# A change to a kernel

A Trainium2 kernel in raw Bass. Each change is traced through the code before it is run; then its result is given, and at the end why.

## The inputs

The reference program's inputs, by name, type and shape:

~~~text
x: float32 [1, 128, 256]
ctx_1024: float32 [1, 12544, 256]
mask_BxSxS2_bf0: bool [1, 128, 12544]
L0_xattn_Wq: float32 [256, 256]
L0_xattn_bq: float32 [256]
L0_xattn_Wk: float32 [256, 256]
L0_xattn_bk: float32 [256]
L0_xattn_Wv: float32 [256, 256]
L0_xattn_bv: float32 [256]
L0_attn_Wqvk: float32 [256, 768]
L0_attn_Wo: float32 [256, 256]
L0_ffn_w_gate: float32 [768, 256]
L0_ffn_w_up: float32 [768, 256]
L0_ffn_w_down: float32 [256, 768]
~~~

## The kernel

This version passes the check below. Parts that the changes do not touch are left out, as marked.

~~~python
import concourse.bass as bass
from concourse import mybir
from contextlib import ExitStack
H = 16
HD = 16
D = H * HD
Q = 128
SK = 12544
F = 768
P = 128
DC = D // P
KT = SK // P
T = 7
NB = KT // T
BK = T * P
HK = BK // 2
HT = H // DC
PR = H // 2
SLOTS = 3
SR = SLOTS * 2 * HD
VW = HD + 1
# ... lines 22 to 30 stand in the diff
FT = F // P
FH = F // 2
def perceiver_layer(nc: bass.Bass, x_d, ctx_d, maskn_d, maskt_d, wqn_d, wqr_d, bqn_d, bqr_d, wk_d, bk_d, wv_d, bv_d,
# ... lines 34 to 36 left out
    ALU, ACT, AX = mybir.AluOpType, mybir.ActivationFunctionType, mybir.AxisListType
# ... lines 38 to 40 left out
    with ExitStack() as stack_of_contexts:
        enter = stack_of_contexts.enter_context
        def sb(name, shape, dt=f32):
            return enter(nc.sbuf_tensor(name, shape, dt))
        def sem(name):
            return enter(nc.semaphore(name))
        early = sb("early", [P, 2 * DC * BK + 2 * BK + 2 * T * H * VW])
# ... lines 48 to 51 left out
        kf = early[:, o1:o1 + 2 * BK].rearrange("p (m k) -> p m k", m=2)
        o2 = o1 + 2 * BK
        v_new = early[:, o2:o2 + 2 * T * H * VW].rearrange("p (b t h w) -> p b t h w", b=2, t=T, h=H)
        WN = 3 * DC * F
        w_raw = early[:, 0:WN]
        late = early[:, WN:WN + 4096]
        k_hi = sb("k_hi", [P, 2, DC, BK], f32r)
        k_lo = sb("k_lo", [P, DC, BK], f32r)
        k_stack = sb("k_stack", [P, 2, PR, BK], f32r)
        ctx_parts = k_stack[:, 1, :, :].rearrange("p (b c l) k -> p b c l k", b=2, c=2)
# ... lines 62 to 68 stand in the diff
        q_pad = sb("q_pad", [P, H, Q], f32r)
        q_stack = sb("q_stack", [P, PR, 2, Q], f32r)
        wqr = sb("wqr", [P, DC * PR * SR])
# ... lines 72 to 75 left out
        wqvk = sb("wqvk", [P, DC, 3 * D])
        wo = sb("wo", [P, DC, D])
# ... lines 78 to 81 left out
        eye = sb("eye", [P, P])
        head_mask = sb("head_mask", [P, HT])
        pair_mask = sb("pair_mask", [P, 2])
# ... lines 85 to 89 left out
        zeros_b = sb("zeros_b", [P, 512], bf16)
        ones_c = sb("ones_c", [P, 1])
# ... lines 92 to 95 left out
        x1 = sb("x1", [P, D])
        x2 = sb("x2", [P, D])
        x3 = sb("x3", [P, D])
        xn = sb("xn", [P, D])
        xt = sb("xt", [P, DC, Q])
        block_max = sb("block_max", [P, 2, H])
        row_max = sb("row_max", [P, H])
        peak = sb("peak", [P, 2])
        stats = sb("stats", [P, 24])
        small = sb("small", [P, 16])
        flag_f = sb("flag_f", [P, 1])
# ... lines 107 to 116 stand in the diff
        ctx_in = sem("ctx_in")
        mask_in = [sem(f"mask_in{i}") for i in range(2)]
# ... lines 119 to 121 left out
        v_stored = [sem(f"v_stored{i}") for i in range(2)]
# ... lines 123 to 127 left out
        max_copied, run_taken = sem("max_copied"), sem("run_taken")
        k_projected, k_evacuated, v_projected, v_evacuated = (
            sem(n) for n in ("k_projected", "k_evacuated", "v_projected", "v_evacuated"))
# ... lines 131 to 133 left out
        scored, exp_done, prob_slots_free, sums_done = (
            sem(n) for n in ("scored", "exp_done", "prob_slots_free", "sums_done"))
        sqrt_asked, sqrt_done = sem("sqrt_asked"), sem("sqrt_done")
        q_ready, q_projected, q_copied, q_spread = sem("q_ready"), sem("q_projected"), sem("q_copied"), sem("q_spread")
        normed, transposed, transposed_copied = sem("normed"), sem("transposed"), sem("transposed_copied")
        flag_asked, flag_summed, flag_ready = sem("flag_asked"), sem("flag_summed"), sem("flag_ready")
        sums_copied, sums_turned = sem("sums_copied"), sem("sums_turned")
        weights_ready, weights_turned, weights_copied = sem("weights_ready"), sem("weights_turned"), sem("weights_copied")
        qk_projected, v2_projected, qk_copied, v2_copied = (
            sem(n) for n in ("qk_projected", "v2_projected", "qk_copied", "v2_copied"))
        self_scored, self_shifted, self_exp, probs_turned, probs_copied, self_attended = (
            sem(n) for n in ("self_scored", "self_shifted", "self_exp", "probs_turned", "probs_copied", "self_attended"))
        wv_ready, wv_turned, wv_copied, wo_done = sem("wv_ready"), sem("wv_turned"), sem("wv_copied"), sem("wo_done")
        peak_ready, peak_spread = sem("peak_ready"), sem("peak_spread")
        ffn_projected, gate_ready, sig_ready = sem("ffn_projected"), sem("gate_ready"), sem("sig_ready")
        o_ready, o_turned, o_copied, down_done, result_ready = (
            sem(n) for n in ("o_ready", "o_turned", "o_copied", "down_done", "result_ready"))
        dve_steps, act_steps = sem("dve_steps"), sem("act_steps")
        s_probs = middle[:, 0:H * Q].rearrange("p (h k) -> p h k", h=H)
        s_probs_t = middle[:, H * Q:2 * H * Q].rearrange("p (h q) -> p h q", h=H)
# ... lines 154 to 158 left out
        down_wt = wqr[:, 0:FT * D].rearrange("p (t o) -> p t o", t=FT)
        q2_pad = late[:, 0:H * Q].rearrange("p (h q) -> p h q", h=H)
        k2_t = late[:, H * Q:H * Q + DC * Q].rearrange("p (m k) -> p m k", m=DC)
        v2_sb = late[:, 2304:2304 + H * VW].rearrange("p (h w) -> p h w", h=H)
        sums_sb = late[:, 2688:3200]
# ... lines 164 to 166 left out
        qr = v_in[0:SR, 0:PR * Q].rearrange("p (a q) -> p a q", a=PR)
        qh = v_in[0:SR, PR * Q:2 * PR * Q].rearrange("p (a q) -> p a q", a=PR)
        hidden = late[:, 3 * F:4 * F]
        hidden_t = middle[:, 0:F].rearrange("p (t q) -> p t q", t=FT)
        block = enter(nc.Block())
        @block.sync
        def _(sp):
# ... lines 174 to 181 left out
            sp.dma_start(head_mask[:], headmask_d).then_inc(masks_in, 16)
            sp.dma_start(pair_mask[0:SR, :], pairmask_d).then_inc(masks_in, 16)
            sp.dma_start(causal[:], causal_d).then_inc(masks_in, 16)
            sp.dma_start(bk[:], bk_d).then_inc(bk_in, 16)
            sp.dma_start(wqr[:, :], wqr_d).then_inc(wqr_in, 16)
            sp.dma_start(mask_all.rearrange("p (b k) -> p b k", b=NB), maskn_d.rearrange("b p k -> p b k")).then_inc(mask_all_in, 16)
# ... lines 188 to 192 left out
            sp.dma_start(wqvk[:], wqvk_d).then_inc(attn_w_in, 16)
            sp.dma_start(wo[:], wo_d).then_inc(attn_w_in, 16)
# ... lines 195 to 198 left out
            def store(s, par):
                for m in range(DC):
                    sp.wait_ge(hi_ready, s * DC + m + 1)
# ... lines 202 to 208 stand in the diff
                store(i * 2 - 2, 0)
                load(i * 2 + 1, 1)
                store(i * 2 - 1, 1)
            def load_back(b, par):
                for m in range(DC):
                    for slot in range(SLOTS):
                        src = (k_lo_d if slot == 2 else k_hi_d)[b, m]
# ... lines 216 to 233 stand in the diff
                sp.wait_ge(lo_stored[m], 16 * NB)
            for par in range(2):
                sp.wait_ge(v_stored[par], 16 * NB // 2)
            sp.wait_ge(lo_ready, NB * DC)
            sp.wait_ge(row_max_ready, NB + 1)
            sp.dma_start(up_raw, wup_d).then_inc(ffn_w_in, 16)
            sp.dma_start(gate_raw, wgate_d).then_inc(ffn_w_in, 16)
            sp.dma_start(down_raw, wdown_d).then_inc(ffn_w_in, 16)
# ... lines 242 to 248 stand in the diff
        def _(pool):
            fills = (early[:, o2:],
# ... lines 251 to 255 left out
            nc.gpsimd.memset(zeros_b[:], 0.0).then_inc(consts_set, 1)
            pool.wait_ge(consts_set, 4)
            def split_context(s, par):
                pool.wait_ge(ctx_hi_ready, s + 1)
                nc.gpsimd.tensor_tensor(ctx_lo[:, par].rearrange("p c k -> p (c k)"), ctx_t,
                                        ctx_hi[:, par].rearrange("p c k -> p (c k)").bitcast(f32),
                                        ALU.subtract).then_inc(ctx_split, 1)
            def split(s, par, first, last=False):
# ... lines 264 to 268 left out
                if not first:
                    pool.wait_ge(max_scored, (s - 1) * H)
# ... lines 271 to 277 stand in the diff
                                            ALU.mult).then_inc(hi_ready, 1)
                    pool.wait_ge(hi_ready, s * DC + m + 1)
                    if not (first and par == 0):
                        pool.wait_ge(lo_stored[m], s * 16)
                    nc.gpsimd.tensor_tensor(k_lo[:, m, :], kf[:, m, :], k_hi[:, par, m, :].bitcast(f32),
                                            ALU.subtract).then_inc(lo_ready, 1)
# ... lines 284 to 303 stand in the diff
                split(i * 2 + 1, 1, False)
# ... lines 305 to 311 stand in the diff
                pool.dma_start(mask_w[:, b, :], maskt_d[b]).then_inc(mask_t_in[b], 16)
            with pool.Fori(1, NB // 2) as i:
                for par in range(2):
                    pool.wait_ge(mask_cast, i * 2 + par + NB - 1)
                    pool.dma_start(mask_w[:, par, :], maskt_d[i * 2 + par]).then_inc(mask_t_in[par], 16)
        @block.scalar
        def _(act):
            steps = [0]
            def link(instruction):
                steps[0] += 1
                instruction.then_inc(act_steps, 1)
                act.wait_ge(act_steps, steps[0])
            def high_context(s, par):
                act.wait_ge(ctx_in, s * 16 + 16)
                nc.scalar.copy(ctx_hi[:, par].rearrange("p c k -> p (c k)"), ctx_t).then_inc(ctx_hi_ready, 1)
            act.wait_ge(sqrt_asked, 1)
            nc.scalar.activation(small[:, 1:2], small[:, 0:1], ACT.Sqrt).then_inc(sqrt_done, 1)
# ... lines 329 to 351 stand in the diff
                    act.wait_ge(max_scored, (s - 1) * H)
# ... lines 353 to 367 stand in the diff
            evacuate(1, 1, True)
            with act.Fori(1, NB // 2 - 1) as i:
# ... lines 370 to 373 left out
            for h in VIA_ACT:
                copy_scores(NB - 1, h)
# ... lines 376 to 392 stand in the diff
            for n in range(3):
# ... lines 394 to 396 left out
            for g in range(4):
                act.wait_ge(self_shifted, g + 1)
                nc.scalar.activation(s_probs[:, 4 * g:4 * g + 4, :], s_probs[:, 4 * g:4 * g + 4, :], ACT.Exp,
                                     scale=1.0 / D ** 0.5).then_inc(self_exp, 1)
# ... lines 401 to 407 stand in the diff
            nc.scalar.activation(sig, gate_q, ACT.Sigmoid).then_inc(sig_ready, 1)
            act.wait_ge(result_ready, 1)
            act.dma_start(out_d, x3[:]).then_inc(out_stored, 16)
        @block.vector
        def _(dve):
            steps = [0]
            def link(instruction):
                steps[0] += 1
                instruction.then_inc(dve_steps, 1)
                dve.wait_ge(dve_steps, steps[0])
            def layernorm(src, nth):
                link(nc.vector.bn_stats(stats[:, 0:6], src))
                link(nc.vector.bn_aggr(stats[:, 8:10], stats[:, 0:6]))
                nc.vector.tensor_scalar(small[:, 0:1], stats[:, 9:10], 1e-5, None, ALU.add).then_inc(sqrt_asked, 1)
# ... lines 422 to 427 left out
            def copy_turned(nth, psum):
                dve.wait_ge(transposed, nth)
                nc.vector.tensor_copy(xt[:, :, :].rearrange("p c q -> p (c q)"), psum).then_inc(transposed_copied, 1)
# ... lines 431 to 442 left out
            dve.wait_ge(masks_in, 48)
            nc.vector.tensor_copy(causal_b[:], causal[:])
            dve.wait_ge(mask_all_in, 16)
            nc.vector.tensor_reduce(flag_f[:], mask_all, AX.X, ALU.max).then_inc(flag_asked, 1)
# ... lines 447 to 457 left out
            link(nc.vector.tensor_scalar(bqr[0:SR, :], bqr[0:SR, :], HD ** -0.5, None, ALU.mult))
# ... lines 459 to 483 stand in the diff
                nc.vector.tensor_tensor(row_max[:, 0:ND], row_max[:, 0:ND], block_max[:, par, 0:ND],
# ... lines 485 to 490 left out
            for tiles, at in ((run_early, ND), (run_late[:, :, :], ND + 2)):
                width = BK // 2
# ... lines 493 to 497 left out
            nc.vector.tensor_scalar(neg_max[:], row_max[:], -1.0, None, ALU.mult).then_inc(row_max_ready, 1)
            dve.wait_ge(max_rows_ready, 2)
            nc.vector.tensor_scalar(q_stack[SR:SR + 1, PR // 2:PR, :, :].rearrange("p a b q -> p (a b q)"),
                                    ps_a[SR:SR + 1, 2:4, :].rearrange("p a q -> p (a q)"), 1.0, None,
                                    ALU.mult).then_inc(max_rows_set, 1)
# ... lines 503 to 517 left out
            nc.vector.tensor_tensor(w_blocks, w_blocks, scale_b, ALU.mult).then_inc(weights_ready, 1)
            dve.wait_ge(bv_in, 16)
            link(nc.vector.tensor_tensor(x1[:], x0[:], bv[:], ALU.add))
            with dve.Fori(1, NB // 2) as i:
                for par in range(2):
                    cast_mask(par, i * 16 + 16, (i * 2 + par - 1) * UNITS)
# ... lines 524 to 539 stand in the diff
                    x3[:, m * Q:(m + 1) * Q].unsqueeze(1).to_broadcast([P, HT, Q]),
                    head_mask[:, :].unsqueeze(2).to_broadcast([P, HT, Q]), ALU.mult)
# ... lines 542 to 548 stand in the diff
                link(nc.vector.tensor_reduce(block_max[:, 0, 4 * g:4 * g + 4], scores, AX.X, ALU.max))
                nc.vector.tensor_tensor(s_probs[:, 4 * g:4 * g + 4, :], scores,
# ... lines 551 to 564 stand in the diff
                                                   AX.XY if len(view.shape) == 3 else AX.X, ALU.max, apply_absolute_value=True)
# ... lines 566 to 572 stand in the diff
            def quantise(dst, src, n):
                link(nc.vector.tensor_scalar(dst, src, small[:, 10 + n:11 + n], MAGIC, ALU.mult, ALU.add))
                link(nc.vector.tensor_scalar(dst, dst, MAGIC, 32767.0, ALU.subtract, ALU.min))
                return nc.vector.tensor_scalar(dst, dst, -32768.0, small[:, 8 + n:9 + n], ALU.max, ALU.mult)
# ... lines 577 to 583 stand in the diff
            quantise(gate_q.rearrange("p (n f) -> p n f", n=2), gate_ps, 1).then_inc(gate_ready, 1)
            link(quantise(up_q.rearrange("p (n f) -> p n f", n=2), up_ps, 0))
# ... lines 586 to 593 left out
            peaks([hidden], 4)
            quantise(hidden, hidden, 0).then_inc(o_ready, 1)
# ... lines 596 to 622 stand in the diff
                if work is None:
# ... lines 624 to 628 left out
            def score_for_max(s, par, h, masked):
                m = h // HT
                if h % HT == 0:
# ... lines 632 to 647 stand in the diff
                        last = nc.tensor.matmul(out, big_eye[:], mask_b[:, par, n * HK:(n + 1) * HK], start=False, stop=True)
# ... lines 649 to 670 left out
            for slot in range(H):
# ... lines 672 to 679 stand in the diff
                pe.wait_ge(q_ready, 1)
                pe.wait_ge(q_copied, 1)
# ... lines 682 to 692 left out
                pe.wait_ge(row_max_ready, NB + 1)
                columns = [h for h in range(H) if h not in VIA_ACT] + list(VIA_ACT)
                for h in range(H):
                    last = nc.tensor.matmul(ps_a[SR:SR + 1, h // 4, (h % 4) * Q:(h % 4 + 1) * Q], neg_max[:, columns.index(h):columns.index(h) + 1], eye_b[:],
# ... lines 697 to 726 stand in the diff
                    pe.wait_ge(stack_in[par], (b - par) * 48 + 96)
                    if masked:
                        pe.wait_ge(mask_cast, b + NB + 1)
                def two_blocks(i, final):
                    for u in range(2 * UNITS):
                        n = i * (2 * UNITS) + u
                        pe.wait_ge(exp_done, n + 1)
                        if not (final and u >= 2 * UNITS - 2):
                            nxt = (u + 2) % (2 * UNITS)
                            if nxt == 0:
# ... lines 737 to 759 stand in the diff
            tiles += [(down_raw, o, t) for t in range(FT) for o in range(DC)]
            for n, (raw, t, c) in enumerate(tiles):
# ... lines 762 to 785 stand in the diff
                for k in range(4):
# ... lines 787 to 789 left out
                nc.tensor.matmul(ps_a[:, g, :], big_eye[:], causal_b[:, :].unsqueeze(1).to_broadcast([P, 4, Q]),
                                 start=False, stop=True, skip_group_check=True).then_inc(self_scored, 1)
            pe.wait_ge(weights_copied, 9)
            pe.wait_ge(v2_copied, 1)
            def attend_self(g):
# ... lines 795 to 801 stand in the diff
                pe.wait_ge(self_exp, g + 1)
# ... lines 803 to 824 stand in the diff
            turn_rows(3)
# ... lines 826 to 832 left out
            spread_peaks(3, 1)
# ... lines 834 to 846 stand in the diff
    import numpy as np
# ... lines 848 to 889 left out
~~~

## The check

Each version is built for the chip and then run in the instruction-level simulator with its race detector on. The run must end, and the outputs must be finite and agree with the reference within bounds. A version can fail by a data race, a semaphore race, a deadlock, NaN or inf, wrong values, a read of memory that it has not written, or a refusal by the build. The simulator fills memory that was never written with NaN and refuses most reads of bytes that still belong to an earlier tile.

## Change 1, to the kernel above

~~~diff
--- before.py
+++ after.py
@@ -22,9 +22,15 @@
 VIA_ACT = (1, 4, 6, 9, 11, 14)
 NA = len(VIA_ACT)
 ND = H - NA
-UNITS = 2 * T
-PROJECTIONS = (("k", 0, 0), ("v", 0), ("k", 0, 1), ("v", 1), ("v", 2), None, ("k", 1, 0), ("v", 3), None,
-               ("k", 1, 1), ("v", 4), None, ("v", 5), None, ("v", 6), None)
+BUFFER = tuple(h % 3 for h in range(H - 1)) + (1,)
+UP = 6
+GROUPS = [range(g, min(g + UP, T * PR)) for g in range(0, T * PR, UP)]
+UNITS = len(GROUPS)
+SLOTS_P = 4
+V_TILES = [range(t, min(t + 2, T)) for t in range(0, T, 2)]
+NV = len(V_TILES)
+PROJECTIONS = (("k", 0, 0), None, ("v", 0), None, ("k", 0, 1), None, ("v", 1), None,
+               ("k", 1, 0), None, ("v", 2), None, ("k", 1, 1), None, ("v", 3), None)
 MAGIC = 12582912.0
 BIG = -float(2 ** 60)
 BLOCK = 32
@@ -62,7 +68,7 @@
         ctx_hi, ctx_lo = ctx_parts[:, :, 0], ctx_parts[:, :, 1]
         middle = sb("middle", [P, 4 * 8 * Q])
         mask_all = middle[:, 0:SK // 4].bitcast(i32)
-        probs = middle[:, :].rearrange("p (s n) -> p s n", s=4)
+        probs = [area[:, n * UP * 2 * Q:(n + 1) * UP * 2 * Q] for area in (middle, late) for n in range(2)]
         v_in = sb("v_in", [P, 2 * T * H * VW])
         v_ring = v_in[:, :].rearrange("p (b t h w) -> p b t h w", b=2, t=T, h=H)
         w_kv = v_in[:, 2 * PR * Q:2 * PR * Q + 2 * DC * D]
@@ -107,10 +113,12 @@
         flag_i = sb("flag_i", [1, 1], i32)
         w_scale = sb("w_scale", [P, WN // BLOCK])
         w_rec = sb("w_rec", [P, WN // BLOCK])
-        ps_a = enter(nc.psum_tensor("ps_a", [P, 4, 512], f32))
-        ps_k = enter(nc.psum_tensor("ps_k", [P, 2, 512], f32))
-        ps_v = enter(nc.psum_tensor("ps_v", [P, 2, 512], f32))
-        attended = ps_k[:, 0, :]
+        ps_a = enter(nc.psum_tensor("ps_a", [P, 6, 512], f32))
+        ps_k = enter(nc.psum_tensor("ps_k", [P, 512], f32))
+        ps_v = enter(nc.psum_tensor("ps_v", [P, 512], f32))
+        attended = ps_k[:, :]
+        ps_x = ps_a[:, 4, :]
+        turn_banks = (ps_v[:, :], ps_a[:, 5, :])
         x_in, eye_in, wqn_in, wqr_in, bq_in, masks_in = (sem(n) for n in ("x_in", "eye_in", "wqn_in", "wqr_in", "bq_in", "masks_in"))
         wkv_in, bk_in, bv_in, mask_all_in, attn_w_in, ffn_w_in = (
             sem(n) for n in ("wkv_in", "bk_in", "bv_in", "mask_all_in", "attn_w_in", "ffn_w_in"))
@@ -202,7 +210,7 @@
                     sp.dma_start(k_hi_d[s, m], k_hi[:, par, m, :].bitcast(f32)).then_inc(hi_stored[par][m], 16)
                     sp.wait_ge(lo_ready, s * DC + m + 1)
                     sp.dma_start(k_lo_d[s, m], k_lo[:, m, :].bitcast(f32)).then_inc(lo_stored[m], 16)
-                sp.wait_ge(v_evacuated, s * T + T)
+                sp.wait_ge(v_evacuated, s * NV + NV)
                 sp.dma_start(v_d[s], v_new[:, par].rearrange("p t h w -> p (t h w)")).then_inc(v_stored[par], 16)
             with sp.Fori(1, NB // 2) as i:
                 load(i * 2, 0)
@@ -216,18 +224,18 @@
                         sp.dma_start(k_stack[slot * 32:slot * 32 + 32, par, m * PR // 2:(m + 1) * PR // 2, :].bitcast(f32),
                                      src.rearrange("(p r) k -> r p k", r=2 * HD)).then_inc(stack_in[par], 16)
                 sp.dma_start(v_in[:, par * T * H * VW:(par + 1) * T * H * VW], v_d[b]).then_inc(v_back[par], 16)
-            sp.wait_ge(q_spread, 6)
+            sp.wait_ge(q_spread, 1)
             sp.wait_ge(w_split, 1)
             for b in range(2):
                 if b == 1:
                     store(NB - 2, 0)
-                    sp.wait_ge(v_projected, NB * T)
+                    store(NB - 1, 1)
+                    sp.wait_ge(v_projected, NB * NV)
                 for m in range(DC):
                     sp.wait_ge(hi_stored[b][m], 16)
                     sp.wait_ge(lo_stored[m], 16 * (b + 1))
                 sp.wait_ge(v_stored[b], 16)
                 load_back(b, b)
-            store(NB - 1, 1)
             for m in range(DC):
                 for par in range(2):
                     sp.wait_ge(hi_stored[par][m], 16 * NB // 2)
@@ -242,7 +250,7 @@
             with sp.Fori(1, NB // 2) as i:
                 for par in range(2):
                     b = i * 2 + par
-                    sp.wait_ge(prob_slots_free, (b - 1) * UNITS + 4)
+                    sp.wait_ge(prob_slots_free, (b - 1) * UNITS + SLOTS_P)
                     load_back(b, par)
             sp.wait_ge(out_stored, 16)
         @block.gpsimd
@@ -271,7 +279,7 @@
                 for m in range(DC):
                     if m or last:
                         pool.wait_ge(lo_ready, s * DC + m)
-                    pool.wait_ge(k_evacuated, s * DC + m + 1)
+                    pool.wait_ge(k_evacuated, (s * DC + m + 1) * 2)
                     if not first:
                         pool.wait_ge(hi_stored[par][m], (s - par) * 8)
                     nc.gpsimd.tensor_tensor(k_hi[:, par, m, :], kf[:, m, :], ones_c[:, 0:1].to_broadcast([P, BK]),
@@ -284,20 +292,6 @@
             split_context(0, 0)
             pool.wait_ge(ctx_split, 1)
             split(0, 0, True)
-            spreads = [0]
-            def spread(instruction):
-                spreads[0] += 1
-                instruction.then_inc(q_spread, 1)
-                pool.wait_ge(q_spread, spreads[0])
-            pool.wait_ge(q_copied, 1)
-            pool.wait_ge(masks_in, 48)
-            for ab in range(2):
-                spread(nc.gpsimd.tensor_scalar(q_stack[0:SR, :, ab, :], qr, pair_mask[0:SR, ab:ab + 1], None, ALU.mult))
-            lo = slice(32, 64)
-            for ab in range(2):
-                spread(nc.gpsimd.tensor_scalar(qh[lo], qr[lo], pair_mask[lo, ab:ab + 1], None, ALU.mult))
-                spread(nc.gpsimd.tensor_tensor(q_stack[lo, :, ab, :], qh[lo], q_stack[lo, :, ab, :].bitcast(f32),
-                                               ALU.subtract))
             split(1, 1, True)
             with pool.Fori(1, NB // 2 - 1) as i:
                 split(i * 2, 0, False)
@@ -305,7 +299,7 @@
             split(NB - 2, 0, False)
             split(NB - 1, 1, False, last=True)
             pool.wait_ge(lo_ready, NB * DC)
-            pool.wait_ge(v_projected, NB * T)
+            pool.wait_ge(v_projected, NB * NV)
             nc.gpsimd.memset(k_stack[SR:SR + 1, 1, :, :].bitcast(f32), 1.0).then_inc(consts_set, 1)
             pool.wait_ge(mask_cast, NB)
             for b in range(2):
@@ -329,23 +323,25 @@
             high_context(0, 0)
             act.wait_ge(bk_in, 16)
             act.wait_ge(consts_set, 1)
-            def evacuate_keys(s, m, first):
-                act.wait_ge(k_projected, s * DC + m + 1)
-                if not first:
+            def evacuate_keys(s, m, n, first):
+                act.wait_ge(k_projected, (s * DC + m) * 2 + n + 1)
+                if not first and n == 0:
                     act.wait_ge(lo_ready, (s - 1) * DC + m + 1)
-                nc.scalar.activation(kf[:, m, :].rearrange("p (n k) -> p n k", n=2), ps_k[:, :, 0:HK], ACT.Identity,
+                nc.scalar.activation(kf[:, m, n * HK:(n + 1) * HK], ps_k[:, 0:HK], ACT.Identity,
                                      bias=bk[:, m:m + 1]).then_inc(k_evacuated, 1)
-            def evacuate_values(s, par, t):
-                act.wait_ge(v_projected, s * T + t + 1)
-                nc.scalar.copy(v_new[:, par, t, :, 0:HD],
-                               ps_v[:, (par + t) % 2, 0:D].rearrange("p (h d) -> p h d", h=H)).then_inc(v_evacuated, 1)
+            def evacuate_values(s, par, k):
+                act.wait_ge(v_projected, s * NV + k + 1)
+                tiles = V_TILES[k]
+                nc.scalar.copy(v_new[:, par, tiles[0]:tiles[-1] + 1, :, 0:HD],
+                               ps_v[:, 0:len(tiles) * D].rearrange("p (t h d) -> p t h d", t=len(tiles), h=H)
+                               ).then_inc(v_evacuated, 1)
             def copy_scores(s, h):
                 k = VIA_ACT.index(h)
                 act.wait_ge(max_scored, s * H + h + 1)
                 if not (isinstance(s, int) and s == 0 and k < 2):
                     act.wait_ge(run_taken, s * NA + k - 1)
                 nc.scalar.copy(staged[:, k % 2, :].rearrange("p (n k) -> p n k", n=2),
-                               ps_a[:, 2 * (h % 2):2 * (h % 2) + 2, 0:HK]).then_inc(max_copied, 1)
+                               ps_a[:, 2 * BUFFER[h]:2 * BUFFER[h] + 2, 0:HK]).then_inc(max_copied, 1)
             def evacuate(s, par, first, last=False):
                 act.wait_ge(mask_in[par], (s - par) * 8 + 16)
                 if not first:
@@ -353,15 +349,15 @@
                 nc.scalar.copy(mask_b[:, par, :], mask_u[:, par, :]).then_inc(mask_cast, 1)
                 if not last:
                     if not (first and par == 0):
-                        act.wait_ge(v_projected, s * T)
+                        act.wait_ge(v_projected, s * NV)
                     high_context(s + 1, 1 - par)
                 if not first:
                     act.wait_ge(v_stored[par], (s - par) * 8)
                 for slot, work in enumerate(PROJECTIONS):
                     if work and work[0] == "v":
                         evacuate_values(s, par, work[1])
-                    if work and work[0] == "k" and work[2] == 1:
-                        evacuate_keys(s, work[1], first and par == 0)
+                    if work and work[0] == "k":
+                        evacuate_keys(s, work[1], work[2], first and par == 0)
                     if slot in VIA_ACT and not (first and par == 0):
                         copy_scores(s - 1, slot)
             evacuate(0, 0, True)
@@ -376,17 +372,20 @@
             act.wait_ge(max_rows_ready, 1)
             nc.scalar.mul(q_stack[SR:SR + 1, 0:PR // 2, :, :].rearrange("p a b q -> p (a b q)"),
                           ps_a[SR:SR + 1, 0:2, :].rearrange("p a q -> p (a q)"), 1.0).then_inc(max_rows_set, 1)
+            for par in range(2):
+                act.wait_ge(v_stored[par], 16 * NB // 2)
             with act.Fori(0, NB // 2) as i:
                 for u in range(2 * UNITS):
                     n = i * 2 * UNITS + u
                     act.wait_ge(scored, n + 1)
                     act.wait_ge(prob_slots_free, n + 1)
-                    half = u % 2
-                    nc.scalar.activation(probs[:, u % 4, :], ps_a[:, 2 * half:2 * half + 2, :].rearrange("p a n -> p (a n)"),
+                    width = len(GROUPS[u % UNITS]) * 2 * Q
+                    nc.scalar.activation(probs[u % SLOTS_P][:, 0:width],
+                                         ps_a[:, 3 * (u % 2):3 * (u % 2) + 3, :].rearrange("p a n -> p (a n)")[:, 0:width],
                                          ACT.Exp).then_inc(exp_done, 1)
             def copy_weights(n, dst):
                 act.wait_ge(weights_turned, n + 1)
-                nc.scalar.copy(dst, ps_v[:, n % 2, :]).then_inc(weights_copied, 1)
+                nc.scalar.copy(dst, turn_banks[n % 2]).then_inc(weights_copied, 1)
             flat_wt = v_in[:, 0:2 * DC * F]
             for n in range(6):
                 copy_weights(n, flat_wt[:, n * 512:(n + 1) * 512])
@@ -401,7 +400,7 @@
             for g in range(4):
                 act.wait_ge(probs_turned, g + 1)
                 nc.scalar.copy(s_probs_t[:, 4 * g:4 * g + 4, :].rearrange("p h q -> p (h q)"),
-                               ps_v[:, g % 2, :]).then_inc(probs_copied, 1)
+                               turn_banks[g % 2]).then_inc(probs_copied, 1)
             act.wait_ge(sqrt_asked, 3)
             nc.scalar.activation(small[:, 1:2], small[:, 0:1], ACT.Sqrt).then_inc(sqrt_done, 1)
             act.wait_ge(gate_ready, 1)
@@ -459,25 +458,34 @@
             nc.vector.scalar_tensor_tensor(qr, ps_a[0:SR, 2:4, :].rearrange("p a (b q) -> p (a b) q", q=Q), HD ** -0.5,
                                            bqr[0:SR, :].unsqueeze(2).to_broadcast([SR, PR, Q]), ALU.mult,
                                            ALU.add).then_inc(q_copied, 1)
+            dve.wait_ge(q_copied, 1)
+            for ab in range(2):
+                link(nc.vector.tensor_scalar(q_stack[0:SR, :, ab, :], qr, pair_mask[0:SR, ab:ab + 1], None, ALU.mult))
+            lo = slice(32, 64)
+            for ab in range(2):
+                link(nc.vector.tensor_scalar(qh[lo], qr[lo], pair_mask[lo, ab:ab + 1], None, ALU.mult))
+                last = nc.vector.tensor_tensor(q_stack[lo, :, ab, :], qh[lo], q_stack[lo, :, ab, :].bitcast(f32), ALU.subtract)
+                if ab == 0:
+                    link(last)
+            last.then_inc(q_spread, 1)
             nc.vector.memset(row_max[:], -3.0e38)
             for tile in (run_early, run_late[:, :, :]):
                 nc.vector.memset(tile, -3.0e38)
             dve.wait_ge(flag_summed, 1)
-            nc.vector.tensor_scalar(flag_i[0:1, 0:1], ps_v[0:1, 1, 0:1], 0.0, None, ALU.is_gt).then_inc(flag_ready, 1)
+            nc.vector.tensor_scalar(flag_i[0:1, 0:1], ps_v[0:1, 0:1], 0.0, None, ALU.is_gt).then_inc(flag_ready, 1)
             def running(h):
                 k = VIA_ACT.index(h)
                 return run_early[:, k, :] if k < 2 else run_late[:, k - 2, :]
             def maxima(s, par):
                 taken = 0
                 for h in range(H):
-                    half = h % 2
                     if h in VIA_ACT:
                         k = VIA_ACT.index(h)
                         dve.wait_ge(max_copied, s * NA + k + 1)
                         nc.vector.tensor_tensor(running(h), running(h), staged[:, k % 2, :], ALU.max).then_inc(run_taken, 1)
                         continue
                     dve.wait_ge(max_scored, s * H + h + 1)
-                    nc.vector.tensor_reduce(block_max[:, par, taken:taken + 1], ps_a[:, 2 * half:2 * half + 2, 0:HK],
+                    nc.vector.tensor_reduce(block_max[:, par, taken:taken + 1], ps_a[:, 2 * BUFFER[h]:2 * BUFFER[h] + 2, 0:HK],
                                             AX.XY, ALU.max).then_inc(max_taken, 1)
                     taken += 1
                 dve.wait_ge(max_taken, s * ND + ND)
@@ -524,16 +532,16 @@
             dve.wait_ge(sums_done, 1)
             nc.vector.tensor_copy(sums_sb, attended).then_inc(sums_copied, 1)
             dve.wait_ge(sums_turned, 1)
-            turned = ps_k[:, 1, :].rearrange("p (h r) -> p h r", r=32)
+            turned = ps_x.rearrange("p (h r) -> p h r", r=32)
             link(nc.vector.reciprocal(stats[:, 0:H], turned[:, :, HD]))
             link(nc.vector.tensor_tensor(xn[:, :].rearrange("p (h d) -> p h d", h=H), turned[:, :, 0:HD],
                                          stats[:, 0:H].unsqueeze(2).to_broadcast([P, H, HD]), ALU.mult))
             link(nc.vector.tensor_tensor(x1[:], x1[:], xn[:], ALU.add))
             layernorm(x1[:], 2).then_inc(normed, 1)
-            copy_turned(2, ps_k[:, 0, 0:D])
+            copy_turned(2, ps_k[:, 0:D])
             dve.wait_ge(qk_projected, 1)
-            nc.vector.tensor_copy(x3[:], ps_k[:, 1, 0:D])
-            link(nc.vector.tensor_copy(k2_t.rearrange("p m k -> p (m k)"), ps_k[:, 1, D:2 * D]))
+            nc.vector.tensor_copy(x3[:], ps_x[:, 0:D])
+            link(nc.vector.tensor_copy(k2_t.rearrange("p m k -> p (m k)"), ps_x[:, D:2 * D]))
             for m in range(DC):
                 last = nc.vector.tensor_tensor(
                     q2_pad[:, m * HT:(m + 1) * HT, :],
@@ -542,7 +550,7 @@
             last.then_inc(qk_copied, 1)
             dve.wait_ge(v2_projected, 1)
             nc.vector.memset(v2_sb[:, :, HD:VW], 1.0)
-            nc.vector.tensor_copy(v2_sb[:, :, 0:HD], ps_k[:, 0, D:2 * D].rearrange("p (h d) -> p h d", h=H)).then_inc(v2_copied, 1)
+            nc.vector.tensor_copy(v2_sb[:, :, 0:HD], ps_k[:, D:2 * D].rearrange("p (h d) -> p h d", h=H)).then_inc(v2_copied, 1)
             for g in range(4):
                 dve.wait_ge(self_scored, g + 1)
                 scores = ps_a[:, g, :].rearrange("p (h k) -> p h k", h=4)
@@ -551,14 +559,14 @@
                                         block_max[:, 0, 4 * g:4 * g + 4].unsqueeze(2).to_broadcast([P, 4, Q]),
                                         ALU.subtract).then_inc(self_shifted, 1)
             dve.wait_ge(self_attended, 1)
-            summed = ps_k[:, 1, 0:H * VW].rearrange("p (h w) -> p h w", h=H)
+            summed = ps_x[:, 0:H * VW].rearrange("p (h w) -> p h w", h=H)
             link(nc.vector.reciprocal(stats[:, 0:H], summed[:, :, HD]))
             nc.vector.tensor_tensor(xn[:, :].rearrange("p (h d) -> p h d", h=H), summed[:, :, 0:HD],
                                     stats[:, 0:H].unsqueeze(2).to_broadcast([P, H, HD]), ALU.mult).then_inc(wv_ready, 1)
             dve.wait_ge(wv_turned, 1)
-            nc.vector.tensor_copy(xt[:, :, :].rearrange("p c q -> p (c q)"), ps_k[:, 0, 0:D]).then_inc(wv_copied, 1)
+            nc.vector.tensor_copy(xt[:, :, :].rearrange("p c q -> p (c q)"), ps_k[:, 0:D]).then_inc(wv_copied, 1)
             dve.wait_ge(wo_done, 1)
-            link(nc.vector.tensor_tensor(x2[:], ps_k[:, 1, 0:D], x1[:], ALU.add))
+            link(nc.vector.tensor_tensor(x2[:], ps_x[:, 0:D], x1[:], ALU.add))
             def peaks(views, nth):
                 for n, view in enumerate(views):
                     last = nc.vector.tensor_reduce(peak[:, n:n + 1], view,
@@ -566,7 +574,7 @@
                 last.then_inc(peak_ready, 1)
                 dve.wait_ge(peak_spread, nth)
                 link(nc.vector.tensor_reduce(small[:, 8:8 + len(views)],
-                                             ps_k[:, 1, 0:len(views) * P].rearrange("p (n k) -> p n k", k=P), AX.X, ALU.max))
+                                             ps_x[:, 0:len(views) * P].rearrange("p (n k) -> p n k", k=P), AX.X, ALU.max))
                 link(nc.vector.tensor_scalar(small[:, 8:8 + len(views)], small[:, 8:8 + len(views)], 1.0 / 32767.0, 1e-12,
                                              ALU.mult, ALU.max))
                 link(nc.vector.reciprocal(small[:, 10:10 + len(views)], small[:, 8:8 + len(views)]))
@@ -577,7 +585,7 @@
             link(layernorm(x2[:], 3))
             peaks([xn[:]], 1)
             quantise(xn[:], xn[:], 0).then_inc(normed, 1)
-            copy_turned(3, ps_k[:, 0, 0:D])
+            copy_turned(3, ps_k[:, 0:D])
             dve.wait_ge(ffn_projected, 1)
             up_ps, gate_ps = ps_a[:, 0:2, 0:FH], ps_a[:, 2:4, 0:FH]
             peaks([up_ps, gate_ps], 2)
@@ -596,27 +604,27 @@
             for n in range(2):
                 dve.wait_ge(o_turned, n + 1)
                 nc.vector.tensor_copy(hidden_t[:, 3 * n:3 * n + 3, :].rearrange("p t q -> p (t q)"),
-                                      ps_v[:, n, 0:3 * Q]).then_inc(o_copied, 1)
+                                      turn_banks[n][:, 0:3 * Q]).then_inc(o_copied, 1)
             dve.wait_ge(down_done, 1)
-            nc.vector.tensor_tensor(x3[:], ps_k[:, 0, 0:D], x2[:], ALU.add).then_inc(result_ready, 1)
+            nc.vector.tensor_tensor(x3[:], ps_k[:, 0:D], x2[:], ALU.add).then_inc(result_ready, 1)
         @block.tensor
         def _(pe):
             part_pairs = ((w_hi, ctx_hi), (w_hi, ctx_lo), (w_lo, ctx_hi))
             terms = [(w, part, c) for w, part in part_pairs for c in range(DC)]
             def project_keys(s, par, m, n):
-                if n == 0 and not (isinstance(s, int) and s == 0 and m == 0):
-                    pe.wait_ge(k_evacuated, s * DC + m)
+                if not (isinstance(s, int) and s == 0 and m == 0 and n == 0):
+                    pe.wait_ge(k_evacuated, (s * DC + m) * 2 + n)
                 for k, (w, part, c) in enumerate(terms):
-                    last = nc.tensor.matmul(ps_k[:, n, 0:HK], w[:, 0, c, m * P:(m + 1) * P],
+                    last = nc.tensor.matmul(ps_k[:, 0:HK], w[:, 0, c, m * P:(m + 1) * P],
                                             part[:, par, c, n * HK:(n + 1) * HK], start=(k == 0), stop=(k == len(terms) - 1))
-                if n == 1:
-                    last.then_inc(k_projected, 1)
-            def project_values(s, par, t):
-                if not (isinstance(s, int) and s == 0 and t < 2):
-                    pe.wait_ge(v_evacuated, s * T + t - 1)
-                for k, (w, part, c) in enumerate(terms):
-                    last = nc.tensor.matmul(ps_v[:, (par + t) % 2, 0:D], part[:, par, c, t * P:(t + 1) * P],
-                                            w[:, 1, c, :], start=(k == 0), stop=(k == len(terms) - 1))
+                last.then_inc(k_projected, 1)
+            def project_values(s, par, k):
+                if not (isinstance(s, int) and s == 0 and k == 0):
+                    pe.wait_ge(v_evacuated, s * NV + k)
+                for n, t in enumerate(V_TILES[k]):
+                    for j, (w, part, c) in enumerate(terms):
+                        last = nc.tensor.matmul(ps_v[:, n * D:(n + 1) * D], part[:, par, c, t * P:(t + 1) * P],
+                                                w[:, 1, c, :], start=(j == 0), stop=(j == len(terms) - 1))
                 last.then_inc(v_projected, 1)
             def project(s, par, slot):
                 work = PROJECTIONS[slot]
@@ -632,16 +640,17 @@
                     pe.wait_ge(hi_ready, s * DC + m + 1)
                 if h == 0 and masked:
                     pe.wait_ge(mask_cast, s + 1)
-                before = (h - 2) % H
-                back = (2 if h < 2 else 0) // 2
-                if not (isinstance(s, int) and s == 0 and h < 2):
+                earlier = [a for a in range(h) if BUFFER[a] == BUFFER[h]]
+                before = earlier[-1] if earlier else max(a for a in range(H) if BUFFER[a] == BUFFER[h])
+                back = 0 if earlier else 1
+                if not (isinstance(s, int) and s == 0 and back):
                     if before in VIA_ACT:
                         pe.wait_ge(max_copied, (s - back) * NA + VIA_ACT.index(before) + 1)
                     else:
                         rank = before - sum(a < before for a in VIA_ACT)
                         pe.wait_ge(max_taken, (s - back) * ND + rank + 1)
                 for n in range(2):
-                    out = ps_a[:, 2 * (h % 2) + n, 0:HK]
+                    out = ps_a[:, 2 * BUFFER[h] + n, 0:HK]
                     last = nc.tensor.matmul(out, q_pad[:, h, :], k_hi[:, par, m, n * HK:(n + 1) * HK],
                                             start=True, stop=not masked)
                     if masked:
@@ -672,8 +681,8 @@
                 project(0, 0, slot)
             pe.wait_ge(flag_asked, 1)
             pe.wait_ge(consts_set, 4)
-            pe.wait_ge(v_evacuated, T)
-            nc.tensor.matmul(ps_v[0:1, 1, 0:1], flag_f[:], ones_c[:], start=True, stop=True).then_inc(flag_summed, 1)
+            pe.wait_ge(v_evacuated, NV)
+            nc.tensor.matmul(ps_v[0:1, 0:1], flag_f[:], ones_c[:], start=True, stop=True).then_inc(flag_summed, 1)
             pe.wait_ge(flag_ready, 1)
             masked_flag = pe.value_load(flag_i[0:1, 0:1], min_val=0, max_val=1)
             def attend(masked):
@@ -697,30 +706,31 @@
                                             start=True, stop=True)
                     if h % HT == HT - 1:
                         last.then_inc(max_rows_ready, 1)
-                pe.wait_ge(k_evacuated, NB * DC)
+                pe.wait_ge(k_evacuated, NB * DC * 2)
                 nc.tensor.matmul(attended, zeros_b[:, 0:P], zeros_b[:], start=True, stop=True,
-                                 skip_group_check=True).then_inc(prob_slots_free, 4)
+                                 skip_group_check=True).then_inc(prob_slots_free, SLOTS_P)
                 pe.wait_ge(max_rows_set, 2)
-                pe.wait_ge(q_spread, 6)
+                pe.wait_ge(q_spread, 1)
                 pe.wait_ge(consts_set, 5)
-                def score(b_par, t, half):
-                    for a in range(4):
-                        bank = 2 * half + a // 2
-                        last = nc.tensor.matmul(ps_a[:, bank, (a % 2) * 2 * Q:(a % 2 + 1) * 2 * Q],
-                                                k_stack[0:SR + 1, b_par, 4 * half + a, t * P:(t + 1) * P],
-                                                q_stack[0:SR + 1, 4 * half + a, :, :].rearrange("p b q -> p (b q)"),
-                                                start=(a % 2 == 0), stop=(a % 2 == 1) and not masked, skip_group_check=True)
-                        if masked and a % 2 == 1:
+                def score(b_par, u):
+                    for k, g in enumerate(GROUPS[u]):
+                        t, a = divmod(g, PR)
+                        bank = 3 * (u % 2) + k // 2
+                        last = nc.tensor.matmul(ps_a[:, bank, (k % 2) * 2 * Q:(k % 2 + 1) * 2 * Q],
+                                                k_stack[0:SR + 1, b_par, a, t * P:(t + 1) * P],
+                                                q_stack[0:SR + 1, a, :, :].rearrange("p b q -> p (b q)"),
+                                                start=(k % 2 == 0), stop=(k % 2 == 1) and not masked, skip_group_check=True)
+                        if masked and k % 2 == 1:
                             last = nc.tensor.matmul(ps_a[:, bank, :], big_eye[:],
                                                     mask_b[:, b_par, t * P:(t + 1) * P].unsqueeze(1).to_broadcast([P, 4, Q]),
                                                     start=False, stop=True, skip_group_check=True)
                     last.then_inc(scored, 1)
-                def add_up(b_par, t, half, slot):
-                    for k in range(8):
-                        h = 8 * half + k
+                def add_up(b_par, u, slot):
+                    for k in range(2 * len(GROUPS[u])):
+                        t, h = divmod(2 * GROUPS[u][0] + k, H)
                         j, c = h % 4, h // 4
                         last = nc.tensor.matmul(attended[32 * j:32 * j + VW, c * Q:(c + 1) * Q], v_ring[:, b_par, t, h, :],
-                                                probs[:, slot, k * Q:(k + 1) * Q], start=False, stop=False,
+                                                probs[slot][:, k * Q:(k + 1) * Q], start=False, stop=False,
                                                 skip_group_check=True)
                     last.then_inc(prob_slots_free, 1)
                 def arrive(b, par):
@@ -737,23 +747,23 @@
                                 arrive(i * 2 + 2, 0)
                             if nxt == UNITS:
                                 arrive(i * 2 + 1, 1)
-                            score(nxt // UNITS, nxt % UNITS // 2, nxt % 2)
+                            score(nxt // UNITS, nxt % UNITS)
                         if u % UNITS == 0:
                             pe.wait_ge(v_back[u // UNITS], i * 16 + 16)
-                        add_up(u // UNITS, u % UNITS // 2, u % 2, u % 4)
+                        add_up(u // UNITS, u % UNITS, u % SLOTS_P)
                 arrive(0, 0)
-                score(0, 0, 0)
-                score(0, 0, 1)
+                score(0, 0)
+                score(0, 1)
                 with pe.Fori(0, NB // 2 - 1) as i:
                     two_blocks(i, False)
                 two_blocks(NB // 2 - 1, True)
             for masked in (False, True):
                 with pe.If(masked_flag == int(masked)):
                     attend(masked)
-            nc.tensor.matmul(ps_v[0:1, 0, 0:1], zeros_b[:, 0:1], zeros_b[:, 0:1], start=True, stop=True).then_inc(sums_done, 1)
+            nc.tensor.matmul(ps_v[0:1, 0:1], zeros_b[:, 0:1], zeros_b[:, 0:1], start=True, stop=True).then_inc(sums_done, 1)
             pe.wait_ge(sums_copied, 1)
             for c in range(4):
-                last = nc.tensor.transpose(ps_k[:, 1, c * P:(c + 1) * P], sums_sb[:, c * P:(c + 1) * P], eye[:])
+                last = nc.tensor.transpose(ps_x[:, c * P:(c + 1) * P], sums_sb[:, c * P:(c + 1) * P], eye[:])
             last.then_inc(sums_turned, 1)
             pe.wait_ge(weights_ready, 1)
             tiles = [(raw, t, c) for raw in (up_raw, gate_raw) for c in range(DC) for t in range(FT)]
@@ -762,24 +772,24 @@
                 group = n // 4
                 if n % 4 == 0 and group >= 2:
                     pe.wait_ge(weights_copied, group - 1)
-                last = nc.tensor.transpose(ps_v[:, group % 2, (n % 4) * P:(n % 4 + 1) * P], raw[:, t, c * P:(c + 1) * P], eye[:])
+                last = nc.tensor.transpose(turn_banks[group % 2][:, (n % 4) * P:(n % 4 + 1) * P], raw[:, t, c * P:(c + 1) * P], eye[:])
                 if n % 4 == 3:
                     last.then_inc(weights_turned, 1)
             def turn_rows(nth):
                 pe.wait_ge(normed, nth)
                 for c in range(DC):
-                    last = nc.tensor.transpose(ps_k[:, 0, c * Q:(c + 1) * Q], xn[:, c * P:(c + 1) * P], eye[:])
+                    last = nc.tensor.transpose(ps_k[:, c * Q:(c + 1) * Q], xn[:, c * P:(c + 1) * P], eye[:])
                 last.then_inc(transposed, 1)
                 pe.wait_ge(transposed_copied, nth)
             turn_rows(2)
             pe.wait_ge(attn_w_in, 32)
             for n, at in enumerate((0, P, 2 * D, 2 * D + P)):
                 for c in range(DC):
-                    last = nc.tensor.matmul(ps_k[:, 1, n * Q:(n + 1) * Q], wqvk[:, c, at:at + P], xt[:, c, :],
+                    last = nc.tensor.matmul(ps_x[:, n * Q:(n + 1) * Q], wqvk[:, c, at:at + P], xt[:, c, :],
                                             start=(c == 0), stop=(c == DC - 1))
             last.then_inc(qk_projected, 1)
             for c in range(DC):
-                last = nc.tensor.matmul(ps_k[:, 0, D:2 * D], xt[:, c, :], wqvk[:, c, D:2 * D], start=(c == 0), stop=(c == DC - 1))
+                last = nc.tensor.matmul(ps_k[:, D:2 * D], xt[:, c, :], wqvk[:, c, D:2 * D], start=(c == 0), stop=(c == DC - 1))
             last.then_inc(v2_projected, 1)
             pe.wait_ge(qk_copied, 1)
             for g in range(4):
@@ -795,7 +805,7 @@
                 pe.wait_ge(probs_copied, g + 1)
                 for k in range(4):
                     h = 4 * g + k
-                    last = nc.tensor.matmul(ps_k[:, 1, h * VW:(h + 1) * VW], s_probs_t[:, h, :], v2_sb[:, h, :],
+                    last = nc.tensor.matmul(ps_x[:, h * VW:(h + 1) * VW], s_probs_t[:, h, :], v2_sb[:, h, :],
                                             start=True, stop=True, skip_group_check=True)
                 return last
             for g in range(4):
@@ -803,22 +813,22 @@
                 if g >= 2:
                     attend_self(g - 2)
                 for k in range(4):
-                    last = nc.tensor.transpose(ps_v[:, g % 2, k * P:(k + 1) * P], s_probs[:, 4 * g + k, :], eye[:])
+                    last = nc.tensor.transpose(turn_banks[g % 2][:, k * P:(k + 1) * P], s_probs[:, 4 * g + k, :], eye[:])
                 last.then_inc(probs_turned, 1)
             attend_self(2)
             attend_self(3).then_inc(self_attended, 1)
             pe.wait_ge(wv_ready, 1)
             for c in range(DC):
-                last = nc.tensor.transpose(ps_k[:, 0, c * Q:(c + 1) * Q], xn[:, c * P:(c + 1) * P], eye[:])
+                last = nc.tensor.transpose(ps_k[:, c * Q:(c + 1) * Q], xn[:, c * P:(c + 1) * P], eye[:])
             last.then_inc(wv_turned, 1)
             pe.wait_ge(wv_copied, 1)
             for c in range(DC):
-                last = nc.tensor.matmul(ps_k[:, 1, 0:D], xt[:, c, :], wo[:, c, :], start=(c == 0), stop=(c == DC - 1))
+                last = nc.tensor.matmul(ps_x[:, 0:D], xt[:, c, :], wo[:, c, :], start=(c == 0), stop=(c == DC - 1))
             last.then_inc(wo_done, 1)
             def spread_peaks(nth, count):
                 pe.wait_ge(peak_ready, nth)
                 for n in range(count):
-                    last = nc.tensor.matmul(ps_k[:, 1, n * P:(n + 1) * P], peak[:, n:n + 1].to_broadcast([P, P]), eye[:],
+                    last = nc.tensor.matmul(ps_x[:, n * P:(n + 1) * P], peak[:, n:n + 1].to_broadcast([P, P]), eye[:],
                                             start=True, stop=True)
                 last.then_inc(peak_spread, 1)
             spread_peaks(1, 1)
@@ -834,13 +844,13 @@
             spread_peaks(4, 1)
             pe.wait_ge(o_ready, 1)
             for t in range(FT):
-                last = nc.tensor.transpose(ps_v[:, t // 3, (t % 3) * Q:(t % 3 + 1) * Q], hidden[:, t * P:(t + 1) * P], eye[:])
+                last = nc.tensor.transpose(turn_banks[t // 3][:, (t % 3) * Q:(t % 3 + 1) * Q], hidden[:, t * P:(t + 1) * P], eye[:])
                 if t % 3 == 2:
                     last.then_inc(o_turned, 1)
             for t in range(FT):
                 if t % 3 == 0:
                     pe.wait_ge(o_copied, t // 3 + 1)
-                last = nc.tensor.matmul(ps_k[:, 0, 0:D], hidden_t[:, t, :], down_wt[:, t, :], start=(t == 0), stop=(t == FT - 1))
+                last = nc.tensor.matmul(ps_k[:, 0:D], hidden_t[:, t, :], down_wt[:, t, :], start=(t == 0), stop=(t == FT - 1))
             last.then_inc(down_done, 1)
 def kernel(x, ctx_1024, mask_BxSxS2_bf0, L0_xattn_Wq, L0_xattn_bq, L0_xattn_Wk, L0_xattn_bk, L0_xattn_Wv, L0_xattn_bv,
            L0_attn_Wqvk, L0_attn_Wo, L0_ffn_w_gate, L0_ffn_w_up, L0_ffn_w_down):
~~~

### Trace

1. The hunks in order.
- Constants: `BUFFER`, `GROUPS`, `UNITS`, `SLOTS_P`, `V_TILES`, `NV`, a new `PROJECTIONS`.
- `probs` becomes four areas, two in `middle` and two in `late`.
- PSUM: `ps_a` 6 banks, `ps_k` 1, `ps_v` 1; `ps_x` is bank 4, `turn_banks` are `ps_v` and bank 5.
- SP: counts with `NV`; `q_spread` 1; `store(NB - 1, 1)` earlier; `SLOTS_P`.
- Pool: `k_evacuated` doubled; the q spreading removed; `NV`.
- ACT: half-block key evacuation, paired value evacuation, `BUFFER` banks, two `v_stored` waits, grouped exp, `turn_banks`.
- DVE: q spreading added; flag in `ps_v`; `BUFFER`; tail reads moved to `ps_x`.
- PE: projections, score waits, grouped attention, tail banks.

2. Constants. T=7, PR=8, so T*PR=56 and `GROUPS` has 10 ranges: nine of six and 54..55. UNITS=10, even, so u%2 continues across blocks; 2*UNITS=20 is a multiple of SLOTS_P=4, so slots continue across trips. `V_TILES` is (0,1),(2,3),(4,5),(6): NV=4. `PROJECTIONS` has 16 entries with four k and four v. PSUM totals 6+1+1 = 8 banks, exactly the count the Trainium skill's PSUM page gives.

3. Key projection through one bank. PE for (s,m,n) waits `k_evacuated >= (s*DC+m)*2+n`; ACT waits `k_projected >= (s*DC+m)*2+n+1`. First trip: (0,0,0) no wait; (0,0,1) waits 1; (1,0,0) waits 4; (13,1,1) waits 55. ACT incs once each, total 56, matching `NB * DC * 2`. Can ACT overwrite `kf` while Pool reads it? At n=0 it waits `lo_ready >= (s-1)*DC+m+1`, Pool's last read of that m; n=1 follows on ACT. Pool reads at `(s*DC+m+1)*2`, both halves. Closed.

4. Values. PE for (s,k) waits `v_evacuated >= s*NV+k`, ACT waits `v_projected >= s*NV+k+1`. Two tiles fill 512 columns; the second group's start clears the bank's bits but not data, and the first group is already complete, so its sums survive. The last k copies only 256 columns. The flag matmul writes `ps_v[0:1, 0:1]` after `v_evacuated` 4, and PE waits `flag_ready` before going on. Closed.

5. Does ACT's earlier key evacuation, at slot 0, close a cycle? It needs `lo_ready` of block s-1, m=0. Pool needs `lo_stored` of s-2, and SP's store needs `v_evacuated` of s-2, all ACT work already behind. ACT's `high_context(s + 1)` precedes the slots, so ctx for the next block does not hang on them. Lines 264-268 and 649-670 are left out; nothing printed closes a loop.

6. Max buffers. `BUFFER` runs 0,1,2,... to h=14 → 2, then h=15 → 1. For h=0 the previous holder is 12, h=1 is 15, h=2 is 14, all of the earlier block (back=1); h=15 waits for 13. h=14 is in VIA_ACT, so h=2 waits `max_copied >= (s-1)*6+6`, which ACT gives at slot 14. For h=3, before is 0, rank 0: `max_taken >= s*10+1`. For h=15, before is 13, rank 13-5=8: s*10+9, the ninth DVE head. Reads use the same index `2*BUFFER[h]`. At s=0, heads 0 and 1 use banks 0-3 after PE's `pe.wait_ge(q_copied, 1)`; banks 4-5 are new. Closed.

7. q spreading on DVE. Is `qr` visible? `dve.wait_ge(q_copied, 1)` follows its increment. `masks_in` 48 was waited on earlier on DVE. Each write to `q_stack` and `qh` is linked before its reader; ab=1 rewrites `qh` after `link(last)`. The last subtract incs `q_spread` to 1, and everything before it is linked, so PE and SP waiting for 1 see all of it. Operands on 32:64 all start in one quadrant, the pointer scalar also. SP then overwrites `v_in` block 0, 0..1903, after that wait; `w_kv` begins at 2048.

8. Does `late` still hold live bytes when exp writes it? WN=4608; `late` is early 4608..8703, and slots 2 and 3 use 4608..7679. This meets `v_new`, and part of `kf` if o1 is 3584. SP's v DMAs read `v_new`: ACT now waits both `v_stored` for 112, and all seven stores per parity give exactly 112. Pool's reads of `kf`: PE waits `consts_set` 5, the memset behind `lo_ready, NB * DC`, before any score, and exp waits `scored`. Can the ACT wait hang? `store(NB - 1, 1)` sits ahead of the b=1 loads and needs only projection-phase work. Weight DMAs write `w_raw`, 0..4607, beside `late`. Closed.

9. Attention loop. Group 0: k=0..5 in banks 0..2; u=1 banks 3..5; u=9 is 2 items in bank 3, width 512. Exp reads just that width, so nothing unwritten. Pairs start at even g, hence share one t, and the mask matmul covers one whole bank. Column k of `add_up` is flat 2*g0+k, giving (t,h) = divmod by 16, the same order as a, b in score; g=7 gives heads 14, 15.
Slot reuse: zero matmul incs 4, exp n waits n+1, meaning n-3 add-ups done, the one from n-4 included. Bank reuse: score u+2 follows `exp_done` n+1. Final trip stops scoring at u=18. SP waits (b-1)*10+4, all adds through block b-2. `cast_mask` takes (b-1)*UNITS, the scores through b-2.

10. First scores overwrite ps_a: `row_max_ready` and `max_rows_set` 2 cover DVE and ACT reads, banks 4 and 5 included. `attended` is zeroed after `k_evacuated` 56.

11. Tail. `sums_sb` at late 2688..3199 overlaps slot 3, but is written after `sums_done`, behind all add-ups; the Trainium skill's TensorE page says matmuls complete in program order. Bank 5 as `turn_banks[1]`: every exp was waited on by PE. Self scores use banks 0-3 and printed FFN reads 0:4, so banks 4 and 5 stay apart. `ps_x` mirrors the former second key bank with `sums_turned`, `qk_copied`, `wv_ready`, `peak_ready` around it. Lines 826-832 are out of view.

12. Weighing: no printed line leaves an access open. The riskiest is exp into `late` over `v_new` and `kf`, closed by `act.wait_ge(v_stored[par], 16 * NB // 2)` and by `consts_set` 5 through `scored`. The forecast is a pass, with left-out waits as the residue.

Verdict before the run: it passes the check (chance of passing: 82 in 100).

### Result

The version passed the check.

## Why change 1 passed

A near version failed with a data race:

~~~text
RaceCondition: Single-core race (core 0)
WRITE(early) without proper synchronization with prior op READ(early) that updates v_stored0 to 112, but this WRITE only waited on v_stored0 >= 96. The prior op is SDMA packets on HWDGE queue of SP (qSPDynamicHW) engines 0,1,2,3,4,5,6,7,8,9,10,11,12,13,14,15 (#115 on engine 0).
Prior Instruction I-197 :  SP DMACopy wait:S[v_evacuated]>=52 out=[dt.float32@v_scratch_set+2924544:[[1904, 128], [1, 1904]]] in=[dt.float32@early_set+5376:[[9184, 128], [1, 1904]]] queue=qSPDynamicHW mode=Copy oob_is_err=True cce_op=AluOpType.bypass single_packet=False ant_dge_precooked=True  update:S[v_stored0]+=16
[cut]
~~~

From that version to this one:

~~~diff
--- before.py
+++ after.py
@@ -230,4 +230,5 @@
                 if b == 1:
                     store(NB - 2, 0)
+                    store(NB - 1, 1)
                     sp.wait_ge(v_projected, NB * NV)
                 for m in range(DC):
@@ -236,5 +237,4 @@
                 sp.wait_ge(v_stored[b], 16)
                 load_back(b, b)
-            store(NB - 1, 1)
             for m in range(DC):
                 for par in range(2):
@@ -373,4 +373,6 @@
             nc.scalar.mul(q_stack[SR:SR + 1, 0:PR // 2, :, :].rearrange("p a b q -> p (a b q)"),
                           ps_a[SR:SR + 1, 0:2, :].rearrange("p a q -> p (a q)"), 1.0).then_inc(max_rows_set, 1)
+            for par in range(2):
+                act.wait_ge(v_stored[par], 16 * NB // 2)
             with act.Fori(0, NB // 2) as i:
                 for u in range(2 * UNITS):
~~~

The risk is the new `probs`, whose slots 2 and 3 lie in `late`: columns 4608 to 7679 of `early`. `v_new` starts at 5376 with 1904 columns per parity, so these slots overwrite all of parity 0 and part of parity 1, which the last two value stores may still be reading. The old `probs` lay wholly in `middle`.

Before the exp loop ACT had waited only `act.wait_ge(v_stored[par], (s - par) * 8)`: 96 for s = 12 and for s = 13. The near version's message shows that gap: a WRITE to `early` knew `v_stored0 >= 96`, while the prior READ, I-197, raises it to 112. I-197 reads from 5376 and waits `v_evacuated` 52 = 12*4+4, so it is `store(NB - 2, 0)`. The writer, which the message does not print, is likely the Exp activation.

The line that holds is `act.wait_ge(v_stored[par], 16 * NB // 2)`, 112 per parity, in front of the loop. `store(NB - 1, 1)` also moves ahead of the second `load_back`; by the printed lines that only meets the wait earlier, since `load_back` waits for no exp (not run without the move).

The deciding rule comes from the message and the code: the overwriter must know that the reading DMA is complete, here by a wait for that DMA's own completion count.

On a chip. No chip run of this version is shown, and a pass in the simulator leaves that open.

The trace in hindsight. The forecast was right. Step 8 decided it: it found slots 2 and 3 over `v_new`, asked whether the stores still read there, and closed it with the two waits for 112; step 12 ranked the same access riskiest.



Step 8's "if o1 is 3584" rested on left-out lines; the message's `early_set+5376` and row of 9184 agree with it. Step 5 left lines 264-268 and 649-670 open, and step 11 lines 826-832; the pass settles these for the checker only.

To carry over. When a buffer moves into memory that an earlier phase used, check that the first writer waits, itself or through another engine, for the last DMA reading there, at that DMA's full final count, and not just at the count left by an earlier loop's wait.
